# A change to a kernel

A Trainium2 kernel in raw Bass. Each change is traced through the code before it is run; then its result is given, and at the end why.

## The inputs

From the reference program:

~~~python
kernel_name = 'mk_sandwich_d4_jaxref_r8_ea86f2'
~~~

The reference program's inputs, by name, type and shape:

~~~text
L0_attn_x: float32 [8, 512, 128]
L0_attn_wq_w: float32 [128, 128]
L0_attn_wq_b: float32 [128]
L0_attn_wk_w: float32 [128, 128]
L0_attn_wk_b: float32 [128]
L0_attn_wv_w: float32 [128, 128]
L0_attn_wv_b: float32 [128]
L0_attn_wo_w: float32 [128, 128]
L0_attn_wo_b: float32 [128]
L0_attn_qn_w: float32 [8]
L0_attn_kn_w: float32 [8]
L0_ffn_w1_w: float32 [512, 128]
L0_ffn_w1_s: float32 [512]
L0_ffn_w2_w: float32 [512, 128]
L0_ffn_w2_s: float32 [512]
L0_ffn_h1_w: float32 [512, 512]
L0_ffn_h1_s: float32 [512]
L0_ffn_h2_w: float32 [512, 512]
L0_ffn_h2_s: float32 [512]
L0_ffn_w3_w: float32 [128, 512]
L0_ffn_w3_s: float32 [128]
L1_attn_W_qkv: float32 [384, 128]
L1_attn_b_qkv: float32 [384]
L1_ffn_norm_scale: float32 [128]
L1_ffn_gate_w: float32 [32, 128]
L1_ffn_gate_b: float32 [32]
L1_ffn_w1: float32 [32, 256, 128]
L1_ffn_b1: float32 [32, 256]
L1_ffn_w2: float32 [32, 128, 128]
L1_ffn_b2: float32 [32, 128]
L2_attn_norm_in_w: float32 [128]
L2_attn_conv_w: float32 [128, 1, 4]
L2_attn_conv_b: float32 [128]
L2_attn_q_w: float32 [128, 1024]
L2_attn_k_w: float32 [128, 1024]
L2_attn_v_w: float32 [128, 1024]
L2_attn_out_w: float32 [1024, 128]
L2_attn_alpha_w: float32 [128, 1024]
L2_attn_alpha_b: float32 [1024]
L2_attn_beta_w: float32 [128, 16]
L2_attn_beta_b: float32 [16]
L2_attn_head_norm_w: float32 [16, 64]
L2_attn_u1_w: float32 [128, 64]
L2_attn_u1_b: float32 [64]
L2_attn_u2_w: float32 [64, 128]
L2_attn_u2_b: float32 [128]
L2_attn_ff_norm_w: float32 [128]
L2_attn_ff_w1: float32 [128, 512]
L2_attn_ff_w3: float32 [128, 512]
L2_attn_ff_w2: float32 [512, 128]
L2_ffn_ln_w: float32 [128]
L2_ffn_Wg: float32 [128, 8]
L2_ffn_bg: float32 [8]
L2_ffn_W1a: float32 [8, 128, 512]
L2_ffn_b1a: float32 [8, 512]
L2_ffn_W1b: float32 [8, 128, 512]
L2_ffn_b1b: float32 [8, 512]
L2_ffn_W2: float32 [8, 512, 128]
L2_ffn_b2: float32 [8, 128]
L3_attn_Wq: float32 [128, 128]
L3_attn_bq: float32 [128]
L3_attn_Wdown: float32 [128, 32]
L3_attn_bdown: float32 [32]
L3_attn_Wup: float32 [32, 256]
L3_attn_bup: float32 [256]
L3_attn_Wout: float32 [128, 128]
L3_attn_bout: float32 [128]
L3_ffn_Wg: float32 [128, 8]
L3_ffn_gamma: float32 [8, 128]
L3_ffn_beta: float32 [8, 128]
L3_ffn_W1: float32 [8, 128, 512]
L3_ffn_b1: float32 [8, 512]
L3_ffn_W2: float32 [8, 512, 128]
L3_ffn_b2: float32 [8, 128]
~~~

## The kernel

This version passes the check below. Parts that the changes do not touch are left out, as marked.

~~~python
from contextlib import ExitStack
import numpy as np
import concourse.bass as bass
from concourse import mybir
F32 = mybir.dt.float32
I32 = mybir.dt.int32
ALU = mybir.AluOpType
ACT = mybir.ActivationFunctionType
AX = mybir.AxisListType
STAGES = (0, 1, 2, 3, 4, 5, 6, 7)
B, L, D = 8, 512, 128
P = 128
# ... lines 13 to 22 left out
    def link(self, ins):
        ins.then_inc(self.sem, 1)
        self.n += 1
        self.eng.wait_ge(self.sem, self.n)
class Core:
    def __init__(self, nc, ctx, A):
# ... lines 29 to 39 left out
        self.psum = ctx.enter_context(nc.psum_tensor("psum", [P, 8, L], F32))
        self.ps = [self.psum[:, i, :] for i in range(8)]
# ... lines 42 to 49 left out
class Stage:
# ... lines 51 to 54 left out
        core.stage_ctx, core.stage_tag, core.tokens = self.ctx, tag, {}
    def sb(self, name, shape, dt=F32):
        return self.ctx.enter_context(self.c.nc.sbuf_tensor(f"{self.tag}_{name}", shape, dt))
# ... lines 58 to 204 left out
HC = HID // P
# ... lines 206 to 363 left out
def stage_moe(core, tag, E, topk, inner, eps, residual, kind):
# ... lines 365 to 404 left out
    n_ready = [s(f"normed{i}_ready") for i in range(2)]
    logits_ready, ex_ready, ex_done = s("logits_ready"), s("ex_ready"), s("ex_done")
    comb_ready, combT_ps, combT_ready = s("combine_ready"), s("combineT_ps"), s("combineT_ready")
    cb_ready, r_free, consts_ready = s("combine_b2_ready"), s("router_bank_free"), s("consts_ready")
    bank_r = c.ps[6]
    with nc.Block() as block:
# ... lines 411 to 423 left out
        def _(pe):
# ... lines 425 to 447 left out
            def up(u, xb):
# ... lines 449 to 451 left out
                if relu:
                    if u % FC == 0:
                        pe.wait_ge(n_ready[e % 2], 1)
                        pe.sem_clear(n_ready[e % 2])
# ... lines 456 to 465 left out
            def down(u):
# ... lines 467 to 472 left out
                for t in range(TB):
                    r = pe.matmul(c.ps[4 + e % 2][:, t * P:(t + 1) * P], h[:, u % 2, t * P:(t + 1) * P],
                                  wd[u // UQ][:, u % UQ, :], start=(m == 0 and t == 0), stop=(m == FC - 1),
                                  skip_group_check=True)
# ... lines 477 to 517 left out
        def _(a):
# ... lines 519 to 535 left out
            a.wait_ge(consts_ready, 1)
            a.sem_clear(consts_ready)
# ... lines 538 to 579 left out
        def _(v):
# ... lines 581 to 614 left out
            def make_normed(e, b):
                if e < E:
                    v.tensor_scalar(nrm[:, e % 2, :], c.xT[:, bass.ds(b * L, L)], eg[:, e:e + 1], eb[:, e:e + 1],
                                    ALU.mult, ALU.add).then_inc(n_ready[e % 2], 1)
# ... lines 619 to 635 left out
            v.sem_inc(consts_ready, 1)
# ... lines 637 to 700 left out
H, HD = 16, 8
# ... lines 702 to 707 left out
def stage_attn0(core):
# ... lines 709 to 745 left out
    def half(h):
        return slice(h * (P // 2), (h + 1) * (P // 2))
    def out_cols(t):
        return (6, t * (H // 2) * PW) if t < 3 else (7, 0)
    with nc.Block() as block:
# ... lines 751 to 768 left out
        def _(pe):
# ... lines 770 to 783 left out
            def project_v():
                for j in range(NB):
                    for h in range(2):
                        r = pe.matmul(c.psum[half(h), 2 + j // 8, (j % 8) * 64:(j % 8 + 1) * 64], xTp[:, j * QB:j * QB + KW],
# ... lines 788 to 790 left out
            def scores(t):
                pe.wait_ge(s_free, 1)
                pe.sem_clear(s_free)
                for n in range(P // QB):
                    j = t * (P // QB) + n
                    for h in range(2):
                        r = pe.matmul(c.psum[n * QB:(n + 1) * QB, h, :], qT[half(h), j * QB:(j + 1) * QB],
                                      kz[half(h), :, j * QB:j * QB + KW], start=True, stop=True)
# ... lines 799 to 806 left out
            def values(t):
# ... lines 808 to 810 left out
                for i in range(H // 2):
                    for n in range(P // QB):
                        r = pe.matmul(c.psum[n * QB:(n + 1) * QB, bank, at + i * PW:at + (i + 1) * PW],
# ... lines 814 to 862 left out
        def _(a):
# ... lines 864 to 891 left out
            def probs_turned():
                a.wait_ge(pt_ps, 1)
                a.sem_clear(pt_ps)
                a.activation(pT[:].rearrange("p i q -> p (i q)"), c.psum[:, 4:6, :].rearrange("p a n -> p (a n)"),
# ... lines 896 to 902 left out
            with a.Fori(0, B) as b:
                a.wait_ge(v_ps, 1)
                a.sem_clear(v_ps)
                for h in range(2):
                    r = a.activation(vz[half(h), :, :, h * (HD + 1):h * (HD + 1) + HD],
                                     c.psum[half(h), 2:4, :].rearrange("p a (j i d) -> p (a j) i d", i=H // 2, d=HD), ACT.Copy)
# ... lines 909 to 925 left out
        def _(v):
# ... lines 927 to 932 left out
            for h in range(2):
                v.memset(vz[half(h), :, :, h * (HD + 1) + HD:(h + 1) * (HD + 1)], 1.0)
# ... lines 935 to 940 left out
            def unscaled():
                v.wait_ge(qk_ps, 1)
                v.sem_clear(qk_ps)
                ch.link(v.tensor_tensor(raw[:].rearrange("p (t h) d -> p t (h d)", t=TB),
                                        c.psum[:, 2:4, :].rearrange("p a (t n) -> p (a t) n", t=2),
# ... lines 946 to 960 left out
            def masked(t):
                v.wait_ge(s_ready, 1)
                v.sem_clear(s_ready)
                ch.link(v.tensor_tensor(pr[:, t, :, :], c.psum[:, 0:2, :].rearrange("p a (h k) -> p (a h) k", k=KW),
# ... lines 965 to 1004 left out
def stage_attn1(core):
# ... lines 1006 to 1025 left out
    o_ready, y_free = s("out_ready"), s("out_free")
# ... lines 1027 to 1158 left out
def stage_attn3(core):
# ... lines 1160 to 1192 left out
    with nc.Block() as block:
# ... lines 1194 to 1312 left out
        def _(v):
# ... lines 1314 to 1321 left out
            def rotate():
# ... lines 1323 to 1328 left out
                kv = c.psum[:, 1:3, :].rearrange("p a (t n) -> p (a t) n", t=2)
# ... lines 1330 to 1333 left out
                half = HD // 2
                for t in range(TB):
# ... lines 1336 to 1339 left out
                    v.tensor_tensor(x2[:, :, 0:half], x[:, :, half:HD],
                                    sin[:, t, 0:half].unsqueeze(1).broadcast_to((P, 2 * H, half)), ALU.mult)
                    r = v.tensor_tensor(x2[:, :, half:HD], x[:, :, 0:half],
                                        sin[:, t, half:HD].unsqueeze(1).broadcast_to((P, 2 * H, half)), ALU.mult)
# ... lines 1344 to 1389 left out
CH = 64
NC = L // CH
LEVELS = 6
# ... lines 1393 to 1396 left out
WCOLS = 5 * P + 2
def stage_delta_in(core):
# ... lines 1399 to 1406 left out
    hs = st.sb("hs", [P, L])
    bt = st.sb("bt", [P, NC, NPAIR])
# ... lines 1409 to 1411 left out
    with nc.Block() as block:
# ... lines 1413 to 1422 left out
        def _(pe):
# ... lines 1424 to 1426 left out
            with pe.Fori(0, B) as b:
# ... lines 1428 to 1439 left out
                for u in range(NC):
                    for h in range(2):
                        r = pe.matmul(c.psum[h * DH:(h + 1) * DH, 6, u * NPAIR:(u + 1) * NPAIR], hs[:, u * CH:(u + 1) * CH],
# ... lines 1443 to 1450 left out
        def _(a):
# ... lines 1452 to 1454 left out
            with a.Fori(0, B) as b:
# ... lines 1456 to 1462 left out
                a.wait_ge(hs_free, 1)
                a.sem_clear(hs_free)
                a.activation(c.xT[:, bass.ds(b * L, L)], cv[:, 1, :], ACT.Silu, bias=cb[:])
                a.activation(hs[:], cv[:, 1, :], ACT.Silu, bias=cb[:]).then_inc(hs_ready, 1)
                a.wait_ge(b_ready, 1)
                a.sem_clear(b_ready)
                ch.link(a.activation(c.beta[:, :, bass.ds(b * TB, TB), :],
                                     bt[:].rearrange("p (t h) a -> p a t h", h=2), ACT.Sigmoid))
                a.sem_inc(b_done, 1)
            a.wait_ge(hs_free, 1)
            a.sem_clear(hs_free)
        @block.vector
        def _(v):
            ch = Chain(v, core.lasting_sem("dve_chain"))
            ch.reset()
            st.wait_loads(v)
            ch.link(v.memset(hp[:], 0.0))
            v.sem_inc(bank_free, 1)
            with v.Fori(0, B) as b:
                ch.reset()
                pre.dve(v, ch, b)
                v.wait_ge(hp_ready, 1)
                v.sem_clear(hp_ready)
                ch.link(v.tensor_scalar(cv[:, 0, :], hp[:, 0:L], cw[:, 0:1], None, ALU.mult))
                for k in range(1, KCONV):
                    r = v.scalar_tensor_tensor(cv[:, k % 2, :], hp[:, k:k + L], cw[:, k:k + 1],
                                               cv[:, (k + 1) % 2, :], ALU.mult, ALU.add)
                    ch.link(r)
                v.sem_inc(cv_ready, 1)
                v.wait_ge(b_ps, 1)
                v.sem_clear(b_ps)
                ch.link(v.tensor_tensor(bt[:], c.ps[6][:, 0:NC * NPAIR].rearrange("p (u a) -> p u a", u=NC),
                                        bb[:].unsqueeze(1).broadcast_to((P, NC, NPAIR)), ALU.add))
                v.sem_inc(bank_free, 1)
                v.sem_inc(b_ready, 1)
                v.wait_ge(b_done, 1)
                v.sem_clear(b_done)
            v.wait_ge(pre.y_free, 1)
            v.sem_clear(pre.y_free)
            v.memset(c.xn[:], 0.0)
    st.ctx.close()
def stage_delta(core):
    st = Stage(core, "e")
    c, nc, s = core, core.nc, core.sem
    load = st.load
    HC = CH // 2
    low = load("low", [P, LEVELS, HC])
    lowi = st.sb("lowi", [P, LEVELS, HC], I32)
    eye = load("eye", [P, CH])
    eyei = st.sb("eyei", [P, CH], I32)
    ow = load("ow", [P, NPAIR, D])
    hnw = load("hnw", [P, NPAIR])
    ones, hm = st.sb("ones", [P, DH]), st.sb("headmask", [P, 2])
    half_power = st.sb("half_power", [P, 16])
    W, hs = st.sb("w", [P, WCOLS]), st.sb("hs", [P, L])
    sq, kn, kqn, kdn = st.sb("sq", [P, 2, L]), st.sb("kn", [P, L]), st.sb("kqn", [P, 2, L]), st.sb("kdn", [P, 2, L])
    al, be, tail, tailn = st.sb("al", [P, L]), st.sb("be", [P, L]), st.sb("tail", [P, L]), st.sb("tailn", [P, L])
    k, kd, kdH, tH = st.sb("k", [P, L]), st.sb("kd", [P, 2, L]), st.sb("kdH", [P, 2, L]), st.sb("tH", [P, TB])
    N = st.sb("N", [P, LEVELS - 1, L])
    T, TT0, TT, TTH = (st.sb(n, [P, L]) for n in ("T", "TT0", "TT", "TTH"))
    Z, ZX, TX, NA = st.sb("Z", [P, NC, HC]), st.sb("ZX", [P, TB, CH]), st.sb("TX", [P, TB, CH]), st.sb("NA", [P, TB, CH])
    AT, ATX = st.sb("AT", [P, L]), st.sb("ATX", [P, TB, 4, CH])
    ket, bvn, bv = st.sb("ket", [P, NC, DH]), st.sb("bvn", [P, NC, DH]), st.sb("bv", [P, NC, DH])
    owp = st.sb("owp", [P, D])
    S, U = st.sb("S", [P, DH]), st.sb("U", [P, 2, DH])
    y, ysq = st.sb("y", [P, L]), st.sb("ysq", [P, L])
    ssb, rk = st.sb("ssb", [P, 2, TB, 2]), st.sb("rk", [P, TB, 2])
    rq = [st.sb(f"rq{n}", [P, 2 * TB]) for n in range(3)]
    su = st.sb("su", [P, TB, 2])
    w_ready, w_free, hs_ready, hs_free = s("w_ready"), s("w_free"), s("hs_ready"), s("hs_free")
    qk_ps, sq_ready, ss_ps, ss_ready, root_ready = s("qk_ps"), s("sq_ready"), s("ss_ps"), s("ss_ready"), s("root_ready")
    rk_ready, rk_ps, ab_ps, al_ready, be_ready = s("rk_ready"), s("rk_ps"), s("ab_ps"), s("alpha_ready"), s("beta_ready")
    kq_ready, kq_pe, kd_ready = s("kq_ready"), s("kq_to_pe"), s("kd_ready")
    v_ps, bv_read, bv_moved = s("v_ps"), s("v_read"), s("bv_moved")
    k_free, kd_free, even_ready, kn_free = s("k_free"), s("kd_free"), s("even_ready"), s("kn_free")
    d_ps, at_free, gr0_ps, gr_ps, gr_fwd, gr_free = s("diag_ps"), s("AT_free"), s("gram0_ps"), s("gram_ps"), s("gram_seen"), s("gram_free")
    n_ready, lv_ready, z_ps, z_ready = s("N_ready"), s("scaled_ready"), s("Z_ps"), s("Z_ready")
    t_ps, t_copied, t_ready, tt_ready = s("T_ps"), s("T_copied"), s("T_ready"), s("TT_ready")
    l5_act, gx_fwd, nx_ready = s("kd5_to_act"), s("cross_seen"), s("cross_ready")
    zx_ps, zx_ready, tx_ps, tx_ready = s("ZX_ps"), s("ZX_ready"), s("TX_ps"), s("TX_ready")
# ... lines 1543 to 1549 stand in the diff
    def half(h):
        return slice(h * DH, (h + 1) * DH)
    def chunk(u):
        return slice(u * CH, (u + 1) * CH)
    def block(t):
        return slice(t * P, (t + 1) * P)
    def odd(ap, m):
        return ap.rearrange("p (b c) -> p b c", c=2 * m)[:, :, m:2 * m]
    def even(ap, m):
        return ap.rearrange("p (b c) -> p b c", c=2 * m)[:, :, 0:m]
    def tails(l, of=tail):
        if l == 0:
            return al[:]
        at = L - (L >> (l - 1))
        return of[:, at:at + (L >> l)]
    def both_odd(ap, m):
        return ap.rearrange("p n (b c) -> p n b c", c=2 * m)[:, :, :, m:2 * m]
    def both_even(ap, m):
        return ap.rearrange("p n (b c) -> p n b c", c=2 * m)[:, :, :, 0:m]
    chunks = lambda ap: ap.rearrange("p (u n) -> p u n", u=NC)
    eyes = eye[:].unsqueeze(1).broadcast_to((P, NC, CH))
    with nc.Block() as block_:
        @block_.sync
        def _(sp):
            st.issue_loads(sp)
            sp.dma_start(W[:], c.A["e_w"][0:P, :]).then_inc(w_ready, 16)
            with sp.Fori(0, LAST + 1) as i:
                sp.wait_ge(w_free, 1)
                sp.sem_clear(w_free)
                sp.dma_start(W[:], c.A["e_w"][bass.ds((((i + 1) % LAST) // B) * P, P), :]).then_inc(w_ready, 16)
            sp.wait_ge(w_free, 1)
            sp.sem_clear(w_free)
        @block_.gpsimd
        def _(g):
            ch = Chain(g, core.lasting_sem("pool_chain"))
            ch.reset()
            def carry_k(l, src):
                m, nb = 1 << l, L >> (l + 1)
                gate = tails(l).rearrange("p (b o) -> p b o", o=2)[:, :, 1:2].broadcast_to((P, nb, m))
                return g.tensor_tensor(even(k[:], m), even(src[:], m), gate, ALU.mult)
            def carry_kq(l, dst, src):
                m, nb = 1 << l, L >> (l + 1)
                gate = tails(l).rearrange("p (b o) -> p b o", o=2)[:, :, 0:1]
                return g.tensor_tensor(both_odd(dst[:], m), both_odd(src[:], m),
                                       gate.unsqueeze(1).broadcast_to((P, 2, nb, m)), ALU.mult)
            def tail_products():
                for l in range(LEVELS + 1):
                    pairs = tails(l, tailn).rearrange("p (b o) -> p b o", o=2)
                    ch.link(g.tensor_tensor(tails(l + 1, tailn), pairs[:, :, 0], pairs[:, :, 1], ALU.mult))
            def hidden(i):
                g.tensor_copy(hs[:], c.xT[:, bass.ds((i % B) * L, L)]).then_inc(hs_ready, 1)
            def roots():
                g.wait_ge(ss_ready, 1)
                g.sem_clear(ss_ready)
                flat_ss = ssb[:].rearrange("p n t h -> p (n t h)")
                g.tensor_tensor(flat_ss, flat_ss, half_power[:], ALU.pow).then_inc(root_ready, 1)
            def gated_queries():
                g.wait_ge(al_ready, 1)
                g.sem_clear(al_ready)
                return g.tensor_tensor(kdn[:, 1, :], kqn[:, 1, :], al[:], ALU.mult)
            def gated_keys():
                g.wait_ge(kq_ready, 1)
                g.sem_clear(kq_ready)
                return g.tensor_tensor(kdn[:, 0, :], kqn[:, 0, :], al[:], ALU.mult)
            def carry(l):
                g.wait_ge(gr_ps, 1)
                g.sem_clear(gr_ps)
                g.sem_inc(gr_fwd, 1)
                r = carry_kq(l, kd, kd)
                if l + 1 == LEVELS:
                    r.then_inc(l5_act, 1)
                carry_k(l, k).then_inc(lv_ready, 1)
            g.memset(half_power[:], 0.5)
            for t in (AT, T, TTH, k, tailn):
                g.memset(t[:], 0.0)
            for t in (NA, ket, bv, ATX, kdH):
                g.memset(t[:], 0.0)
            g.memset(tH[:], 0.0)
            ch.link(g.memset(N[:], 0.0))
            g.sem_inc(kdh_done, 1)
            g.sem_inc(rs_ready, 1)
            hidden(0)
            roots()
            gated_queries()
            ch.link(gated_keys())
            g.sem_inc(kd_ready, 1)
            g.sem_inc(kd_free, 1)
            tail_products()
            with g.Fori(0, LAST + 1) as i:
                ch.reset()
                g.wait_ge(k_free, 1)
                g.sem_clear(k_free)
                carry_k(0, kn)
                carry_kq(0, kd, kdn).then_inc(lv_ready, 1)
                ch.link(g.tensor_copy(tail[:], tailn[:]))
                carry(1)
                g.sem_inc(kn_free, 1)
                g.wait_ge(hs_free, 1)
                g.sem_clear(hs_free)
                hidden(i + 1)
                g.tensor_copy(owp[:], ow[:, bass.ds(((i + LAST - 1) % LAST) // B, 1), :].rearrange("p o d -> p (o d)"))
                carry(2)
                carry(3)
                roots()
                carry(4)
                gated_queries()
                tail_products()
                carry(5)
                gated_keys().then_inc(kd_ready, 1)
                g.wait_ge(su_ready, 1)
                g.sem_clear(su_ready)
                flat_su = su[:].rearrange("p t h -> p (t h)")
                g.tensor_tensor(flat_su, flat_su, c.mhalf[:, 0:2 * TB], ALU.pow).then_inc(rs_ready, 1)
                g.wait_ge(gr_ps, 1)
                g.sem_clear(gr_ps)
                g.sem_inc(gx_fwd, 1)
                carry_k(LEVELS, k).then_inc(ks_done, 1)
                carry_kq(LEVELS, kdH, kd).then_inc(kdh_done, 1)
                g.tensor_copy(tH[:], tails(LEVELS + 1)).then_inc(kd_free, 1)
            g.wait_ge(hs_free, 1)
            g.sem_clear(hs_free)
        @block_.tensor
        def _(pe):
            st.wait_loads(pe)
            pe.wait_ge(consts_ready, 1)
            pe.sem_clear(consts_ready)
            def diagonal():
                pe.wait_ge(ket_ready, 1)
                pe.sem_clear(ket_ready)
                for u in range(NC):
                    for h in range(2):
                        r = pe.matmul(c.psum[half(h), X_, chunk(u)], kn[half(h), chunk(u)], kqn[half(h), 1, chunk(u)],
                                      start=True, stop=True)
                r.then_inc(d_ps, 1)
            def gram(l, keys, gated, done):
                m = 1 << l
                free = gr_free if l else nx_ready
                pe.wait_ge(free, 1)
                pe.sem_clear(free)
                for u in range(NC):
                    for h in range(2):
                        r = pe.matmul(c.psum[half(h), G_, chunk(u)], keys[half(h), chunk(u)],
                                      both_odd(gated[half(h), :, chunk(u)], m), start=True, stop=True)
                r.then_inc(done, 1)
            def scaled_gram(l):
                pe.wait_ge(lv_ready, 1)
                pe.sem_clear(lv_ready)
                gram(l, k, kd, gr_ps)
            def cross_gram():
                pe.wait_ge(lv_ready, 1)
                pe.sem_clear(lv_ready)
                pe.wait_ge(gr_free, 1)
                pe.sem_clear(gr_free)
                for t in range(TB):
                    for h in range(2):
# ... lines 1705 to 1718 stand in the diff
                pe.wait_ge(t_ready, 1)
                pe.sem_clear(t_ready)
                for u in range(NC):
                    for h in range(2):
                        r = pe.matmul(c.psum[half(h), Z_, u * HC:(u + 1) * HC], N[half(h), l - 1, chunk(u)],
                                      even(T[half(h), chunk(u)], 1 << l), start=True, stop=True)
                r.then_inc(z_ps, 1)
            def t_step(l):
                pe.wait_ge(z_ready, 1)
                pe.sem_clear(z_ready)
                if l > 1:
                    pe.wait_ge(tt_ready, 1)
                    pe.sem_clear(tt_ready)
                left = (TT0, TT, TT, TT, TTH)[l - 1]
                for u in range(NC):
                    for h in range(2):
                        r = pe.matmul(even(c.psum[half(h), T_, chunk(u)], 1 << l), left[half(h), chunk(u)], Z[half(h), u, :],
                                      start=False, stop=False, skip_group_check=True)
                r.then_inc(t_ps, 1)
            def cross_z():
                pe.wait_ge(t_ready, 1)
                pe.sem_clear(t_ready)
                for t in range(TB):
                    for h in range(2):
                        r = pe.matmul(c.psum[half(h), Z_, chunk(t)], NA[half(h), t, :], T[half(h), chunk(2 * t)], start=True, stop=True)
                r.then_inc(zx_ps, 1)
            def cross_t():
                pe.wait_ge(zx_ready, 1)
                pe.sem_clear(zx_ready)
                pe.wait_ge(tt_ready, 1)
                pe.sem_clear(tt_ready)
                for t in range(TB):
                    for h in range(2):
                        r = pe.matmul(c.psum[half(h), Z_, chunk(TB + t)], ZX[half(h), t, :], TTH[half(h), chunk(2 * t + 1)],
                                      start=True, stop=True)
                r.then_inc(tx_ps, 1)
            def solve(t):
                if t == 0:
                    pe.wait_ge(tx_ready, 1)
                    pe.sem_clear(tx_ready)
                else:
                    pe.wait_ge(r_ready, 1)
                    pe.sem_clear(r_ready)
                for h in range(2):
                    pe.matmul(c.psum[half(h), H_, P:P + DH], TTH[half(h), chunk(2 * t)], bv[half(h), 2 * t, :], start=True, stop=True)
                for h in range(2):
                    pe.matmul(c.psum[half(h), H_, P + DH:2 * P], TX[half(h), t, :], bv[half(h), 2 * t, :], start=True, stop=False)
                for h in range(2):
                    r = pe.matmul(c.psum[half(h), H_, P + DH:2 * P], TTH[half(h), chunk(2 * t + 1)], bv[half(h), 2 * t + 1, :],
                                  start=False, stop=True)
                r.then_inc(u_ps, 1)
            def state_and_output(t):
                pe.wait_ge(u_ready, 1)
                pe.sem_clear(u_ready)
                if t + 1 < TB:
                    for n in range(2):
                        for h in range(2):
                            r = pe.matmul(c.psum[half(h), H_, 2 * P:2 * P + DH], ket[half(h), 2 * t + n, :], U[half(h), n, :],
                                          start=(n == 0), stop=(n == 1))
                    r.then_inc(s_ps, 1)
                for h in range(2):
                    pe.matmul(c.psum[half(h), O_, block(t)], U[half(h), 0, :], ATX[half(h), t, 0:2, :],
                              start=(t == 0), stop=False, skip_group_check=True)
                for h in range(2):
                    r = pe.matmul(c.psum[half(h), O_, chunk(2 * t + 1)], U[half(h), 1, :], ATX[half(h), t, 2, :],
                                  start=False, stop=True, skip_group_check=True)
                if t + 1 == TB:
                    r.then_inc(o_ps, 1)
            def from_state(t):
                if t == 1:
                    pe.wait_ge(kdh_done, 1)
                    pe.sem_clear(kdh_done)
                pe.wait_ge(s_ready, 1)
                pe.sem_clear(s_ready)
                for n in range(2):
                    for h in range(2):
                        r = pe.matmul(c.psum[half(h), H_, chunk(n)], kdH[half(h), 0, chunk(2 * t + n)], S[half(h), :],
                                      start=True, stop=True)
                r.then_inc(p_ps, 1)
                for h in range(2):
                    pe.matmul(c.psum[half(h), O_, block(t)], S[half(h), :], kdH[half(h), 1, block(t)],
                              start=True, stop=False, skip_group_check=True)
            def project_qk():
                pe.wait_ge(w_ready, 16)
                pe.sem_clear(w_ready)
                pe.wait_ge(hs_ready, 1)
                pe.sem_clear(hs_ready)
                for n in range(2):
                    r = pe.matmul(c.ps[Q_ + n][:], W[:, n * P:(n + 1) * P], hs[:], start=True, stop=True)
                r.then_inc(qk_ps, 1)
            def square_sums():
                pe.wait_ge(sq_ready, 1)
                pe.sem_clear(sq_ready)
                for n in range(2):
                    for t in range(TB):
                        at = 2 * (n * TB + t)
                        r = pe.matmul(c.ps[X_][:, at:at + 2], sq[:, n, block(t)], hm[:], start=True, stop=True)
                r.then_inc(ss_ps, 1)
            def project_gates():
                for n in range(2):
                    r = pe.matmul(c.ps[Q_ + n][:], W[:, (2 + n) * P:(3 + n) * P], hs[:], start=True, stop=True)
                r.then_inc(ab_ps, 1)
            def key_norms():
                pe.wait_ge(rk_ready, 1)
                pe.sem_clear(rk_ready)
                for h in range(2):
                    r = pe.matmul(c.psum[half(h), X_, :], ones[:], sq[:, h, :], start=True, stop=True)
                r.then_inc(rk_ps, 1)
            def project_v():
                for u in range(NC):
                    for h in range(2):
                        r = pe.matmul(c.psum[half(h), Q_, chunk(u)], hs[:, chunk(u)], W[:, 4 * P + h * DH:4 * P + (h + 1) * DH],
                                      start=True, stop=True)
                r.then_inc(v_ps, 1)
            def head_sums():
                pe.wait_ge(kq_pe, 1)
                pe.sem_clear(kq_pe)
                pe.wait_ge(y_ready, 1)
                pe.sem_clear(y_ready)
                for t in range(TB):
                    r = pe.matmul(c.ps[X_][:, 2 * t:2 * t + 2], ysq[:, block(t)], hm[:], start=True, stop=True)
                r.then_inc(sy_ps, 1)
            def output():
                pe.wait_ge(bv_read, 1)
                pe.sem_clear(bv_read)
                for t in range(TB):
                    for h in range(2):
                        r = pe.matmul(c.ps[Q_ + h][:, block(t)], y[half(h), block(t)],
                                      owp[half(h), :], start=True, stop=True)
                r.then_inc(out_ps, 1)
            def keys_by_tokens():
                pe.wait_ge(ks_done, 1)
                pe.sem_clear(ks_done)
                for u in range(NC):
                    for h in range(2):
                        r = pe.matmul(c.psum[half(h), X_, chunk(u)], k[half(h), chunk(u)], eye[half(h), :], start=True, stop=True)
                r.then_inc(ke_ps, 1)
            project_qk()
            square_sums()
            project_gates()
            key_norms()
# ... lines 1860 to 1865 stand in the diff
            def step():
                pe.wait_ge(kd_ready, 1)
                pe.sem_clear(kd_ready)
                gram(0, kn, kdn, gr0_ps)
# ... lines 1870 to 1876 stand in the diff
                solve(0)
                z_step(1)
                state_and_output(0)
                scaled_gram(2)
                from_state(1)
                t_step(1)
                solve(1)
                pe.wait_ge(out_free, 1)
                pe.sem_clear(out_free)
                project_qk()
                z_step(2)
                state_and_output(1)
                scaled_gram(3)
                from_state(2)
                t_step(2)
                solve(2)
                square_sums()
                project_gates()
                z_step(3)
                state_and_output(2)
                scaled_gram(4)
                from_state(3)
                t_step(3)
                solve(3)
                key_norms()
                z_step(4)
                state_and_output(3)
                scaled_gram(5)
                project_v()
                t_step(4)
                head_sums()
                z_step(5)
                output()
                cross_gram()
                t_step(5)
                keys_by_tokens()
            with pe.Fori(0, (LAST + 1) // UNROLL):
                for _ in range(UNROLL):
                    step()
            for token in (nx_ready, t_ready, tt_ready, ket_ready, kdh_done, kd_ready):
                pe.wait_ge(token, 1)
                pe.sem_clear(token)
        @block_.scalar
        def _(a):
            st.wait_loads(a)
            a.sem_inc(nx_ready, 1)
            a.sem_inc(t_ready, 1)
            a.sem_inc(ket_ready, 1)
            a.sem_inc(at_free, 1)
            def squares():
                a.wait_ge(qk_ps, 1)
                a.sem_clear(qk_ps)
                a.activation(sq[:], c.psum[:, Q_:Q_ + 2, :], ACT.Square)
            def raw_qk():
                a.activation(kqn[:, 1, :], c.ps[Q_][:], ACT.Copy)
                a.activation(kn[:], c.ps[K_][:], ACT.Copy).then_inc(sq_ready, 1)
            def gate_alpha():
                a.wait_ge(ab_ps, 1)
                a.sem_clear(ab_ps)
                a.activation(al[:], c.ps[Q_][:], ACT.Sigmoid, bias=W[:, 5 * P:5 * P + 1]).then_inc(al_ready, 1)
# ... lines 1937 to 1944 stand in the diff
                    a.activation(even(T[:], 1 << l), even(c.ps[T_][:], 1 << l), ACT.Copy).then_inc(t_ready, 1)
                    a.drain().then_inc(t_copied, 1)
            def z_copy():
                a.wait_ge(z_ps, 1)
                a.sem_clear(z_ps)
                a.activation(flat(Z), c.ps[Z_][:, 0:NC * HC], ACT.Copy).then_inc(z_ready, 1)
            def u_copy():
                a.wait_ge(u_ps, 1)
                a.sem_clear(u_ps)
                a.activation(flat(U), c.ps[H_][:, P:2 * P], ACT.Copy).then_inc(u_ready, 1)
            squares()
            raw_qk()
            gate_alpha()
            gate_beta()
            a.sem_inc(bv_moved, 1)
            with a.Fori(0, LAST + 1) as i:
                a.wait_ge(kd_free, 1)
                a.sem_clear(kd_free)
                a.activation(odd(k[:], 1), odd(kn[:], 1), ACT.Copy).then_inc(k_free, 1)
                a.wait_ge(zx_ps, 1)
                a.sem_clear(zx_ps)
                a.activation(flat(ZX), c.ps[Z_][:, 0:TB * CH], ACT.Copy).then_inc(zx_ready, 1)
                a.activation(both_even(kd[:], 1), both_even(kdn[:], 1), ACT.Copy).then_inc(even_ready, 1)
                t_copy(0)
                u_copy()
                z_copy()
                t_copy(1)
                u_copy()
                squares()
                z_copy()
                a.wait_ge(kn_free, 1)
                a.sem_clear(kn_free)
                raw_qk()
                t_copy(2)
                u_copy()
                z_copy()
                gate_alpha()
                t_copy(3)
                gate_beta()
                u_copy()
                a.activation(flat(bv), flat(bvn), ACT.Copy).then_inc(bv_moved, 1)
                z_copy()
                a.wait_ge(o_ps, 1)
                a.sem_clear(o_ps)
                a.activation(y[:], c.ps[O_][:], ACT.Copy)
                a.activation(ysq[:], c.ps[O_][:], ACT.Square).then_inc(y_ready, 1)
                t_copy(4)
                a.wait_ge(l5_act, 1)
                a.sem_clear(l5_act)
                a.activation(both_even(kdH[:], CH), both_even(kd[:], CH), ACT.Copy)
                z_copy()
                a.wait_ge(gx_fwd, 1)
                a.sem_clear(gx_fwd)
                cross = c.ps[G_].rearrange("p (t n j) -> p t n j", n=2, j=CH)
                a.activation(NA[:], cross[:, :, 0, :], ACT.Copy)
                a.activation(ATX[:, :, 1, :], cross[:, :, 1, :], ACT.Copy).then_inc(nx_ready, 1)
                t_copy(5)
                a.activation(ATX[:].rearrange("p t (a b) j -> p t a b j", b=2)[:, :, :, 0, :],
                             AT[:].rearrange("p (t a j) -> p t a j", a=2, j=CH), ACT.Copy).then_inc(at_free, 1)
                a.wait_ge(ke_ps, 1)
                a.sem_clear(ke_ps)
                a.activation(flat(ket), c.ps[X_][:], ACT.Copy).then_inc(ket_ready, 1)
            a.wait_ge(kd_free, 1)
            a.sem_clear(kd_free)
        @block_.vector
        def _(v):
            ch = Chain(v, core.lasting_sem("dve_chain"))
            ch.reset()
            v.memset(ones[:], 1.0)
            v.memset(su[:], 0.0)
            v.memset(rq[1][:], 1.0)
            ch.link(v.memset(hm[:], 0.0))
            for h in range(2):
                v.memset(hm[half(h), h:h + 1], 1.0)
            st.wait_loads(v)
            v.tensor_copy(lowi[:], low[:])
            v.tensor_copy(eyei[:], eye[:])
            v.tensor_tensor(ow[:], ow[:], hnw[:].unsqueeze(2).broadcast_to((P, NPAIR, D)), ALU.mult)
            ch.link(v.tensor_copy(chunks(TT0[:]), eyes))
            v.sem_inc(consts_ready, 1)
            v.sem_inc(tt_ready, 1)
            def masked(l, seen):
                m = 1 << l
                nb = HC // m
                v.wait_ge(seen, 1)
                v.sem_clear(seen)
                gr = c.ps[G_].rearrange("p (u n b c) -> p u n b c", n=2, u=NC, c=m)
# ... lines 2032 to 2038 stand in the diff
            def transposed(l):
                v.wait_ge(t_copied, 1)
                v.sem_clear(t_copied)
                if l < LEVELS - 1:
                    v.transpose((TTH if l == LEVELS - 2 else TT)[:], T[:]).then_inc(tt_ready, 1)
                    return
                for h in range(2):
                    lo = h * DH
                    r = v.transpose(chunks(TTH[lo:lo + HC, :])[:, :, HC:], chunks(T[lo + HC:lo + DH, :])[:, :, 0:HC])
                r.then_inc(tt_ready, 1)
            def state(t):
                v.wait_ge(s_ps, 1)
                v.sem_clear(s_ps)
                new = c.ps[H_][:, 2 * P:2 * P + DH]
                r = v.scalar_tensor_tensor(S[:], S[:], tH[:, t:t + 1], new, ALU.mult, ALU.add) if t else v.tensor_copy(S[:], new)
                r.then_inc(s_ready, 1)
            def residual(t):
                v.wait_ge(p_ps, 1)
                v.sem_clear(p_ps)
                own = flat(bv)[:, block(t)]
                v.tensor_tensor(own, own, c.ps[H_][:, 0:P], ALU.add).then_inc(r_ready, 1)
            def accumulate(i, h, ts):
                for t in ts:
                    acc = c.xn[:, bass.ds(((i + B - 2) % B) * TB + t, 1), :].rearrange("p o d -> p (o d)")
                    r = v.scalar_tensor_tensor(acc, c.ps[Q_ + h][:, block(t)], su[:, t, h:h + 1], acc, ALU.mult, ALU.add)
                return r
            def sums_in():
                v.wait_ge(ss_ps, 1)
                v.sem_clear(ss_ps)
                v.tensor_copy(ssb[:].rearrange("p n t h -> p (n t h)"), c.ps[X_][:, 0:4 * TB]).then_inc(ss_ready, 1)
            def norms():
                v.wait_ge(root_ready, 1)
                v.sem_clear(root_ready)
                ch.link(v.tensor_scalar(ssb[:], ssb[:], DELTA_EPS, None, ALU.add))
                nq = ssb[:, 0].rearrange("p t h -> p (t h)")
                v.scalar_tensor_tensor(rq[2][:], nq, DELTA_EPS, nq, ALU.mult, ALU.mult)
                ch.link(v.reciprocal(rk[:], ssb[:, 1]))
            def key_scales(h):
                return v.tensor_tensor(sq[:, h, :].rearrange("p (t n) -> p t n", t=TB),
                                       c.ident[:].unsqueeze(1).broadcast_to((P, TB, P)),
                                       rk[:, :, h:h + 1].broadcast_to((P, TB, P)), ALU.mult)
            def normed_keys():
                v.wait_ge(rk_ps, 1)
                v.sem_clear(rk_ps)
                ch.link(v.tensor_tensor(kn[:], kn[:], c.ps[X_][:], ALU.mult))
                v.wait_ge(be_ready, 1)
                v.sem_clear(be_ready)
                ch.link(v.scalar_tensor_tensor(kqn[:, 0, :], kn[:], -1.0, be[:], ALU.mult, ALU.mult))
                v.sem_inc(kq_pe, 1)
                v.sem_inc(kq_ready, 1)
            def values(i):
                v.wait_ge(bv_moved, 1)
                v.sem_clear(bv_moved)
                v.wait_ge(v_ps, 1)
                v.sem_clear(v_ps)
                v.sem_inc(hs_free, 1)
                v.sem_inc(w_free, 1)
                beta = flat(c.beta[:, :, :, :].rearrange("p a t h -> p a (t h)"))[
                    :, bass.ds(((i % LAST) // B) * B * NC + (i % B) * NC, NC)]
                v.tensor_tensor(bvn[:], c.ps[Q_].rearrange("p (u d) -> p u d", d=DH),
                                beta.unsqueeze(2).broadcast_to((P, NC, DH)), ALU.mult).then_inc(bv_read, 1)
            sums_in()
            norms()
            key_scales(0)
            key_scales(1).then_inc(rk_ready, 1)
            normed_keys()
            values(0)
            with v.Fori(0, LAST + 1) as i:
                ch.reset()
                rest = masked(0, gr0_ps)
                v.wait_ge(at_free, 1)
                v.sem_clear(at_free)
                rest()
                v.wait_ge(tx_ps, 1)
                v.sem_clear(tx_ps)
                v.tensor_copy(flat(TX), c.ps[Z_][:, TB * CH:]).then_inc(tx_ready, 1)
                v.wait_ge(rs_ready, 1)
                v.sem_clear(rs_ready)
                v.wait_ge(out_ps, 1)
                v.sem_clear(out_ps)
# ... lines 2119 to 2126 left out
                ch.link(v.copy_predicated(chunks(AT[:]), eyei[:].unsqueeze(1).broadcast_to((P, NC, CH)), chunks(c.ps[X_])))
# ... lines 2128 to 2130 left out
                accumulate(i, 1, (2, 3)).then_inc(out_free, 1)
# ... lines 2132 to 2158 left out
            v.wait_ge(out_ps, 1)
            v.sem_clear(out_ps)
# ... lines 2161 to 2314 left out
        core = Core(nc, ctx, A)
# ... lines 2316 to 2341 left out
def layout(I):
    A = {"x": I["L0_attn_x"].reshape(B * L, D), "ident": np.eye(P, dtype=np.float32)}
# ... lines 2344 to 2347 left out
    A.update(a0_wqk=np.concatenate([f("wq_w").T, f("wk_w").T], 1),
# ... lines 2349 to 2351 left out
             a0_headmask=np.tile(np.repeat(np.eye(H // 2, dtype=np.float32), HD, axis=0), (2, 1)),
             a0_window=np.where(np.stack([seen, seen & ~early], 1), 0.0, NEG).astype(np.float32))
    f = lambda n: I["L0_ffn_" + n]
    A.update(f0_w1=f("w1_w").T, f0_w2=f("w2_w").T, f0_s1=columns(f("w1_s")), f0_s2=columns(f("w2_s")),
             f0_g1=columns(f("h1_s")), f0_g2=columns(f("h2_s")), f0_h1=kmajor(f("h1_w").T),
             f0_h2=kmajor(f("h2_w").T), f0_w3=kmajor(f("w3_w").T), f0_s3=rows(f("w3_s")))
# ... lines 2358 to 2364 left out
    A.update(a1_wq=w[0:D].T, a1_wk=w[D:2 * D].T, a1_wv=w[2 * D:].T, a1_bq=columns(bias[0:D]),
             a1_bk=columns(bias[D:2 * D]), a1_bv=rows(bias[2 * D:]),
             a1_causal=np.where(i[None, :] <= i[:, None], 0.0, NEG).astype(np.float32))
    f = lambda n: I["L2_attn_" + n]
    A.update(d_gamma=columns(f("norm_in_w")), d_cw=f("conv_w").reshape(D, KCONV), d_cb=columns(f("conv_b")),
             d_betaw=f("beta_w").reshape(D, NPAIR, 2).transpose(0, 2, 1).reshape(D, 2 * NPAIR),
             d_betab=np.repeat(f("beta_b").reshape(NPAIR, 2).T, DH, axis=0))
# ... lines 2372 to 2381 left out
    A.update(e_hnw=columns(f("head_norm_w").reshape(-1)), e_low=np.stack(masks, 1).astype(np.float32), e_ow=f("out_w").reshape(NPAIR, P, D).transpose(1, 0, 2),
             e_eye=np.tile(np.eye(CH, dtype=np.float32), (2, 1)))
    A.update(g_u1=f("u1_w"), g_u1b=f("u1_b").reshape(RANK, 1), g_u2=f("u2_w"), g_u2b=rows(f("u2_b")),
             g_w1=f("ff_w1"), g_w3=f("ff_w3"), g_w2=kmajor(f("ff_w2")), g_gamma=columns(f("ff_norm_w")))
    f = lambda n: I["L3_attn_" + n]
    up, bup = f("Wup").reshape(LAT, H, 2, HD), f("bup").reshape(H, 2, HD)
    A.update(a3_wq=f("Wq"), a3_bqk=rows(np.stack([f("bq"), bup[:, 0].reshape(D)])).reshape(P, 2, D),
             a3_wd=f("Wdown"), a3_bd=f("bdown").reshape(LAT, 1),
             a3_wkv=up.transpose(0, 2, 1, 3).reshape(LAT, 2 * D), a3_bv=rows(bup[:, 1].reshape(D)),
             a3_wo=f("Wout"), a3_bo=rows(f("bout")))
# ... lines 2392 to 2394 left out
    A.update(a3_cos=tiles(np.concatenate([np.cos(ang), np.cos(ang)], 1)),
             a3_sin=tiles(np.concatenate([-np.sin(ang), np.sin(ang)], 1)))
    f = lambda n: I["L1_ffn_" + n]
    A.update(m1_gate=f("gate_w").T, m1_gate_b=rows(f("gate_b")), m1_b2=f("b2"), m1_gamma=columns(f("norm_scale")),
             m1_ba=f("b1")[:, 0::2].reshape(UNITS, P).T, m1_bb=f("b1")[:, 1::2].reshape(UNITS, P).T)
# ... lines 2400 to 2403 left out
    A.update(m2_gate=f("Wg"), m2_gate_b=rows(f("bg")), m2_b2=f("b2"), m2_gamma=columns(f("ln_w")),
             m2_ba=f("b1a").reshape(UNITS, P).T, m2_bb=f("b1b").reshape(UNITS, P).T)
# ... lines 2406 to 2409 left out
    A.update(m3_gate=f("Wg"), m3_gate_b=np.zeros((P, 8), np.float32), m3_b2=f("b2"), m3_eg=f("gamma").T,
             m3_eb=f("beta").T, m3_ba=f("b1").reshape(UNITS, P).T)
# ... lines 2412 to 2424 left out
~~~

## The check

Each version is built for the chip and then run in the instruction-level simulator with its race detector on. The run must end, and the outputs must be finite and agree with the reference within bounds. A version can fail by a data race, a semaphore race, a deadlock, NaN or inf, wrong values, a read of memory that it has not written, or a refusal by the build. The simulator fills memory that was never written with NaN and refuses most reads of bytes that still belong to an earlier tile.

## Change 1, to the kernel above

~~~diff
--- before.py
+++ after.py
@@ -1543,7 +1543,7 @@
     ks_done, ke_ps, ket_ready, kdh_done = s("ks_done"), s("ke_ps"), s("ket_ready"), s("kdH_done")
     u_ps, u_ready, s_ps, s_ready, p_ps, r_ready = s("U_ps"), s("U_ready"), s("S_ps"), s("S_ready"), s("P_ps"), s("R_ready")
     o_ps, y_ready, sy_ps, su_ready, rs_ready = s("O_ps"), s("y_ready"), s("ysum_ps"), s("ysum_ready"), s("scale_ready")
-    out_ps, out_free, consts_ready = s("out_ps"), s("out_free"), s("consts_ready")
+    out_ps, out_free, consts_ready, t0_ready = s("out_ps"), s("out_free"), s("consts_ready"), s("T0_ready")
     Z_, T_, G_, H_, O_, Q_, K_, X_ = range(8)
     LAST = B * NPAIR
     UNROLL = 5
@@ -1705,14 +1705,6 @@
                         r = pe.matmul(c.psum[half(h), G_, block(t)], k[half(h), chunk(2 * t)], kd[half(h), :, chunk(2 * t + 1)],
                                       start=True, stop=True)
                 r.then_inc(gr_ps, 1)
-            def first_step():
-                pe.wait_ge(n_ready, 1)
-                pe.sem_clear(n_ready)
-                for u in range(NC):
-                    for h in range(2):
-                        r = pe.matmul(c.psum[half(h), T_, chunk(u)], TT0[half(h), chunk(u)], eye[half(h), :],
-                                      start=(u == 0), stop=False, skip_group_check=True)
-                r.then_inc(t_ps, 1)
             def z_step(l):
                 pe.wait_ge(n_ready, 1)
                 pe.sem_clear(n_ready)
@@ -1860,6 +1852,7 @@
             pe.wait_ge(kq_pe, 1)
             pe.sem_clear(kq_pe)
             project_v()
+            pe.matmul(c.ps[T_][:], W[:, 0:P], hs[:], start=True, stop=True)
             pe.wait_ge(bv_read, 1)
             pe.sem_clear(bv_read)
             pe.sem_inc(out_ps, 1)
@@ -1870,7 +1863,6 @@
                 cross_z()
                 diagonal()
                 cross_t()
-                first_step()
                 pe.wait_ge(even_ready, 1)
                 pe.sem_clear(even_ready)
                 scaled_gram(1)
@@ -1937,8 +1929,9 @@
             def gate_beta():
                 a.activation(be[:], c.ps[K_][:], ACT.Sigmoid, bias=W[:, 5 * P + 1:5 * P + 2]).then_inc(be_ready, 1)
             def t_copy(l):
-                a.wait_ge(t_ps, 1)
-                a.sem_clear(t_ps)
+                token = t_ps if l else t0_ready
+                a.wait_ge(token, 1)
+                a.sem_clear(token)
                 if l == 0:
                     a.activation(T[:], c.ps[T_][:], ACT.Copy).then_inc(t_ready, 1)
                 else:
@@ -2032,7 +2025,8 @@
                 wide = lambda ap: ap.rearrange("p (b c) -> p b c", c=m).unsqueeze(1).broadcast_to((P, NC, nb, m))
                 cols = lambda ap: ap.rearrange("p (u b c) -> p u b c", u=NC, c=2 * m)[:, :, :, m:2 * m]
                 if l == 0:
-                    v.copy_predicated(cols(TT0[:]), wide(lowi[:, 0, :]), gr[:, :, 0]).then_inc(n_ready, 1)
+                    ch.link(v.copy_predicated(cols(TT0[:]), wide(lowi[:, 0, :]), gr[:, :, 0]))
+                    v.transpose(c.ps[T_], TT0[:]).then_inc(t0_ready, 1)
                 else:
                     v.tensor_tensor(cols(N[:, l - 1, :]), gr[:, :, 0], wide(low[:, l, :]), ALU.mult).then_inc(n_ready, 1)
                 return lambda: v.copy_predicated(cols(AT[:]), wide(lowi[:, l, :]), gr[:, :, 1]).then_inc(gr_free, 1)
~~~

### Trace

1. Hunks in order.
 - Hunk 1 adds semaphore `t0_ready`.
 - Hunk 2 deletes `first_step` (PE: wait and clear `n_ready`, 16 matmuls into bank `T_` = 1, inc `t_ps`).
 - Hunk 3 adds one prologue matmul: `W[:, 0:P]`, `hs` into the whole of `T_`, `start=True`.
 - Hunk 4 drops the `first_step()` call between `cross_t()` and the `even_ready` wait.
 - Hunk 5 makes `t_copy(0)` wait and clear `t0_ready`; `t_copy(1..5)` keep `t_ps`.
 - Hunk 6 links the level 0 `copy_predicated` on TT0 to the chain, then runs `v.transpose(c.ps[T_], TT0[:])` with inc `t0_ready`, and drops that `n_ready` inc.

2. Counts per trip. `n_ready`: `masked(0)` no longer increments; levels 1..5 give 5, and `z_step(1..5)` take 5. `t_ps`: `t_step(1..5)` give 5, `t_copy(1..5)` take 5. `t0_ready`: one each side. After the last trip (i = LAST = B*NPAIR) all three stand at 0, and the epilogue token list names none of them. The names in the stage add up to 64 semaphores with the new one, against the 256 on the core, of which some are reserved.

3. Value of the transpose. VectorE transposes 32x32 blocks only, each in place. Is that a full transpose for TT0? TT0 starts as `eyes`, 64x64 identities per half and chunk. Level 0 has m = 1: `cols` picks odd columns, and the mask for level 0 belongs to pairs of neighbours, so nonzeros lie in 2x2 diagonal blocks. These sit inside the diagonal 32x32 blocks. An off-diagonal 32x32 block is zero, and transposing zero in place is harmless. The old matmul gave `TT0.T @ eye`, the same numbers. Level 4 of `transposed` relies on the same shape.

4. Legality. Output `c.ps[T_]` is [128, 512] fp32, one 2 KiB bank; VectorE may write PSUM with a 4-byte dtype, as the Trainium skill's PSUM page states. Input is [128, 512] fp32 in SBUF, the same form as `v.transpose(...TT..., T[:])`. The skill's transpose table lists SBUF as this path's destination without stating a prohibition on PSUM; some risk stays with the builder.

5. Accumulation. `t_step` uses `start=False`, so it adds only where the written bit is set. VectorE does not touch those bits (Trainium skill, PSUM). Who sets them? The new prologue matmul has M = 128 and N = 512 with `start=True`: it clears the bank's bits in all four quadrants, then sets them on all 512 columns. Later matmuls into `T_`: only `t_step`, with `start=False`. No `first_mm` reaches bank 1 again in this stage, so on trips 0, 20 and the last the bits are set when DVE lays down the seed. `t_step(1)` then adds to T0 rather than overwriting. `skip_group_check=True` remains on those matmuls, so a closed group is not checked. The stale product from the prologue is replaced whole by the transpose.

6. Prologue matmul reads. It stands after `project_v`, whose last matmul increments `v_ps`. DVE's `values(0)` then does `v.sem_inc(hs_free, 1)`. Can `hs` or `W` be overwritten under the new matmul?
 - `hs`: the Pool waits `hs_free` only after `carry(1)`, which needs `gr_ps` from `scaled_gram(1)`, a later matmul on PE. PE matmuls complete in program order, so the read is done.
 - `W`: SP reloads after `w_free`. No printed line increments it: `values`, all of the DVE prologue, PE, ACT and Pool lack it. The only places left are unseen DVE lines inside or after the loop, all behind `rest = masked(0, gr0_ps)`, whose `gr0_ps` comes from `gram(0)`, later on PE. Ordered.

7. Prologue write against the first DVE transpose: the same `gr0_ps` wait covers it. No other engine touches bank 1 before then in this stage.

8. Next trip's transpose against the old trip's reader. `t_copy(5)` of trip i reads `T_`. DVE writes `T_` in trip i+1 after `gr0_ps`; `gram(0)` needs `nx_ready`, which ACT raises before `t_copy(5)`. So `gr0_ps` does not order this pair. Is there another path? `transposed(5)` waits `t_copied`, raised by `a.drain()` after that activation. Its call is in left-out lines, but its place can be bounded: `cross_t` of trip i+1 waits the `tt_ready` it gives, and DVE waits `tx_ps` from `cross_t`. The lines from the loop head to the `tx_ps` wait are printed and hold no `transposed`. It must therefore stand in trip i, before `masked(0)`. Hence `T_` is free of both ACT and `t_step(5)` when DVE writes. This also orders the clear of `t0_ready` in trip i before its next inc.

9. Forward order on `T_`. DVE transpose, `t0_ready`, ACT copy, `t_ready`, `z_step(1)`, `z_ps`, `z_copy`, `z_ready`, `t_step(1)`. PE enters bank 1 only after both DVE and ACT have left. Between `gram(0)` and `t_step(1)` PE writes Z_, X_, G_, H_ and O_, never bank 1.

10. TT0. The transpose reads what `copy_predicated` just wrote on DVE; `ch.link` waits for its completion, which closes the same-engine hazard. PE's remaining read, `t_step(1)` with `left = TT0`, follows through the step 9 path. In trip i+1 the TT0 write comes after `t_step(5)` of trip i by `t_copied`. The chain gains one count in each trip; `ch.reset()` opens each.

11. Waits that left with `first_step`.
 - G_: `scaled_gram(1)` waits `gr_free`, raised by the AT `copy_predicated` after the linked TT0 one, so both reads of G_ are finished.
 - T in SBUF: ACT overwrites T in `t_copy(0)` while `cross_z` reads `T[half(h), chunk(2 * t)]`. Formerly `t_ps` ordered it; now ACT's earlier `a.wait_ge(zx_ps, 1)` does, since `cross_z` raises it on its last matmul. DVE's read in `transposed(5)` precedes the link wait and `t0_ready`.
 - TX: `z_step(1)` rewrites Z_ after `solve(0)` waited `tx_ready`; ZX is covered by `zx_ready`.
 - `n_ready`: the inc of `masked(1)` follows `scaled_gram(1)`, and PE's last clear was in `z_step(5)` of the previous trip. For l = 2..5, `z_step(l-1)` precedes `scaled_gram(l)` on PE.

12. Deadlock. `t_copy(0)` needs DVE's transpose, which needs only `gr0_ps` and the self-link. That needs `kd_ready` and `nx_ready`, seeded for trip 0 and raised before ACT reaches the next `t_copy(0)`. No cycle.

13. Weighing. No fault was found. The riskiest new access is DVE's write of bank 1 next to the previous trip's `t_copy(5)`, closed by `v.wait_ge(t_copied, 1)`; the riskiest value is the DVE-laid seed, closed by the prologue `start=True` matmul over the full bank. What stays open is the builder's view of a transpose into PSUM. The forecast is a pass.

Verdict before the run: it passes the check (chance of passing: 85 in 100).

### Result

The version failed with a data race.

~~~text
RaceCondition: Single-core race (core 0)
WRITE(e_w) without proper synchronization with prior op READ(e_w) which is PE instruction #4632, but this WRITE is only synchronized with PE instructions through #4631. The current op is SDMA packets on HWDGE queue of SP (qSPDynamicHW) engines 0,1,2,3,4,5,6,7,8,9,10,11,12,13,14,15 (#56 on engine 0).
Prior Instruction I-3858 :  PE Matmult out=[dt.float32@psum_set+512:[[4096, 128], [1, 512]]] in=[dt.float32@e_hs_set:[[512, 128], [1, 512]], dt.float32@e_w_set:[[642, 128], [1, 128]]] start_tensor_calc=True stop_tensor_calc=True tile_size=(128, 128) tile_position=(0, 0) 
Current Instruction I-3662 :  SP DMACopy out=[dt.float32@e_w_set:[[642, 128], [1, 642]], R64[SP_bcreg0_lo:SP_bcreg0_hi]] in=[dt.float32@in_e_w_set:R[SP_tmp_3660][[642, 128], [1, 642]], R64[SP_bcreg0_lo:SP_bcreg0_hi]] queue=qSPDynamicHW mode=Copy oob_is_err=True cce_op=AluOpType.bypass single_packet=False ant_dge_precooked=True  update:S[e_w_ready]+=16
~~~

## Trying a fix

The message sets the SP DMA I-3662, which writes `e_w`, against PE matmul I-3858, instruction #4632, which reads `e_w` and `e_hs` and writes PSUM at +512. That is the added prologue matmul; the DMA is ordered only through #4631, the last matmul of `project_v()`. That one raises `v_ps`, on which `values(0)` does `v.sem_inc(w_free, 1)`, and SP then reloads `W`. Step 6 missed this printed increment. A repair must put the added read before the matmul that raises `v_ps`. Moving the line above `project_v()` does so without a new token. In `step()`, no `W` read lies between `project_v()` and the next `w_ready` wait.

~~~diff
--- before.py
+++ after.py
@@ -1852,6 +1852,6 @@
             pe.wait_ge(kq_pe, 1)
             pe.sem_clear(kq_pe)
+            pe.matmul(c.ps[T_][:], W[:, 0:P], hs[:], start=True, stop=True)
             project_v()
-            pe.matmul(c.ps[T_][:], W[:, 0:P], hs[:], start=True, stop=True)
             pe.wait_ge(bv_read, 1)
             pe.sem_clear(bv_read)
~~~

PE matmuls complete in program order, so `v_ps` now covers the moved reads of `W` and `hs`, and `w_free` follows it. The semaphore counts and bank `T_` are unchanged, and the written bits are still set over the whole bank before the loop. The build evidently accepted the transpose into PSUM, since the run began. What may still show is a later race or wrong value on `T_` in the loop, partly through left-out lines; a pass is likely. Chance of passing: 88 in 100.

The patched version passed the check.

The run confirms that the message's race is gone and that no other check fails in the simulator; the patched version was not run on a chip. The patch cures the fault by placing the added read under the existing `v_ps`, with no new semaphore. It keeps the whole change and gives up only that `v_ps` now also waits for the moved matmul. The try's "must" is too strong: with the added matmul left after `project_v()`, raising `v_ps` on that matmul instead of on the last one of `project_v()` would order the read too (not run).

## Why change 1 failed

The deciding rule comes from the code and the message: a semaphore raised by one matmul covers PE work only up to that matmul. Before the change, `project_v` was the last reader of `W` there, so its `v_ps` covered every read.

On a chip the failing version's read is unordered too, but its product is dead: only the written bits are wanted, and `v.transpose(c.ps[T_], TT0[:])` replaces all 128 x 512 values after `gr0_ps`. By the code, overwritten weights would change no result (not run).

The trace in hindsight. Step 6 went wrong: "`w_free`. No printed line increments it: `values`, all of the DVE prologue, PE, ACT and Pool lack it." The printed `values` holds `v.sem_inc(hs_free, 1)` and, on the next line, `v.sem_inc(w_free, 1)`. The step quoted the first and missed the second, then placed the increment behind `masked(0)` and `gr0_ps` and closed with "Ordered". Reading those two lines together with the new matmul's missing `then_inc` would have shown the race.

The `hs` half of the step holds, since Pool refills `hs` only after `carry(1)`. Step 13's "No fault was found" falls with step 6. The count of 64 names in step 2 is right, and so are steps 5 and 8 on the bits and on `t_copied`. Step 4's doubt about a transpose into PSUM did not come true in the simulator: the patched version keeps that line and passes.

To carry over. When a matmul is added after the one whose semaphore frees its operands, follow each operand's free token (`w_free`, `hs_free`) to its increment and see which PE instruction that increment really covers.
